# A change to a kernel

A Trainium2 kernel in raw Bass. Each change is traced through the code before it is run; then its result is given, and at the end why.

## The inputs

From the reference program:

~~~python
kernel_name = 'mk_gnn_preln_d2_gnn_r8_2a121a'
~~~

The reference program's inputs, by name, type and shape:

~~~text
x: float32 [1250, 512]
src: int32 [40000]
dst: int32 [40000]
edge_attr_64: float32 [40000, 64]
edge_weight: float32 [40000]
L0_gnn_W1: float32 [1088, 512]
L0_gnn_b1: float32 [512]
L0_gnn_W2: float32 [512, 512]
L0_gnn_b2: float32 [512]
L0_gnn_W3: float32 [1024, 512]
L0_gnn_b3: float32 [512]
L0_gnn_W4: float32 [512, 512]
L0_gnn_b4: float32 [512]
L0_gnn_gamma: float32 [512]
L0_gnn_beta: float32 [512]
L1_gnn_U: float32 [512, 64]
L1_gnn_s: float32 [64]
L1_gnn_Vt: float32 [64, 512]
L1_gnn_bias: float32 [512]
~~~

## The kernel

This version passes the check below. Parts that the changes do not touch are left out, as marked.

~~~python
import concourse.bass as bass
from concourse import mybir
from concourse.alu_op_type import AluOpType as ALU
from contextlib import ExitStack
F32 = mybir.dt.float32
F32R = mybir.dt.float32r
I32 = mybir.dt.int32
ACT = mybir.ActivationFunctionType
AX = mybir.AxisListType
P = 128
H = 512
KC = H // P
N = 1250
NCH = -(-N // P)
NP = NCH * P
NTAIL = N - (NCH - 1) * P
E = 40000
SUB = 4
G = SUB * P
NG = -(-E // G)
FULL = E // G
ETAIL = E - FULL * G
ED = 64
R = 64
WIN = 32
LN_EPS = 1e-5
XMAX = 20.0
SQ = 2.0 ** 32
# ... lines 29 to 34 stand in the diff
Q = 4
QC = NP // Q
HALFN = NP // 2
EQ = 8
EC = NP // EQ
EWIN = 16
KEYS = EQ * EWIN
HSUB = SUB // 2
# ... lines 43 to 47 left out
class At:
    def __init__(self, reg, const):
        self.reg, self.const = reg, const
    def __add__(self, n):
        return At(self.reg, self.const + n)
    def val(self, mult=1, add=0):
        c = self.const * mult + add
        return c if self.reg is None else self.reg * (2 * SUB * mult) + c
# ... lines 56 to 67 left out
    def has(self, n):
        return self.reg is not None or 0 <= self.const < n
# ... lines 70 to 111 left out
class Chain:
# ... lines 113 to 134 left out
    def done(self, steps, times=1):
# ... lines 136 to 139 left out
        self.sem, self.n = sem, 0
# ... lines 141 to 144 left out
def gnn_two_layers(nc, x, src_idx, dst_rows, src_cols, dst_cols, eaT, ew_cols, W1, b1, W2, b2, W3, b3, W4, b4,
# ... lines 146 to 148 left out
    def sem(name):
        assert name not in names
        names.add(name)
        return ctx.enter_context(nc.semaphore(name))
# ... lines 153 to 163 left out
    def row_bcast(ap, n, parts):
        return ap.rearrange("(a n) -> a n", a=1).to_broadcast([parts, n])
    A_d = dram("A_tab", (NP, H))
    Bh_d = dram("Bh_tab", (NP, H))
    Bl_d = dram("Bl_tab", (NP, H))
    agg_d = dram("agg_tab", (NP, H))
    Sh_d = dram("Sh_tab", (NP, R))
    Sl_d = dram("Sl_tab", (NP, R))
    win_d = dram("win_tab", (NG, 4))
    M_d = dram("M_tab", (NP * EQ, EC))
    with ctx:
        pst, sb, _ = scope()
        ctx.enter_context(pst)
        ident = sb("ident", [P, P])
# ... lines 178 to 182 left out
        nTh = sb("nTh", [P, KC, NP], F32R)
        nTl = sb("nTl", [P, KC, NP], F32R)
# ... lines 185 to 187 left out
        with st:
            VV = sb_late("VV", [P, H])
# ... lines 190 to 194 left out
        with st:
            w1h = sb_early("w1h", [P, 2 * KC, H], F32R)
# ... lines 197 to 202 left out
        with st:
            ta = [sb_early(f"ta{i}", [P, H]) for i in range(2)]
# ... lines 205 to 225 left out
        def load_v3(e):
# ... lines 227 to 246 left out
        est, sb, _ = scope()
        base_b = sb("base_b", [P, NG, 4])
        base_i = sb("base_i", [1, 3 * NG], I32)
        W2h = sb("W2h", [P, KC, H], F32R)
        W2raw, W2l = twice(sb, "W2l", [P, KC, H])
        b2b = sb("b2b", [P, H])
        iota_q = sb("iota_q", [P, EC])
        iota_k = sb("iota_k", [P, KEYS])
        scol8 = sb("scol8", [P, NG * SUB])
# ... lines 256 to 261 stand in the diff
        db = [sb(f"db{i}", [64, G], I32) for i in range(2)]
        q_z = sem("q_z")
        q_in = [sem(f"e_in{i}") for i in range(2)]
        q_ix = [sem(f"e_ix{i}") for i in range(2)]
# ... lines 266 to 271 stand in the diff
            link(e.tensor_scalar(t, t, -0.5, 1.5, ALU.mult, ALU.add))
            link(e.tensor_tensor(r, r, t, ALU.mult))
        st, sb1, ps1 = scope()
        with st:
            xs = sb1("xs", [P, NCH, H])
            hs = xs
            w1raw, w1l = twice(sb1, "w1l", [P, 2 * KC, H])
            wcraw = sb1("wcraw", [P, H])
            b1b = sb1("b1b", [P, H])
            dsti = sb1("dsti", [NG, G], I32)
            dcoli = sb1("dcoli", [P, NG * SUB], I32)
# ... lines 283 to 288 left out
            span = sb1("span", [NG, 3])
            far = sb1("far", [1, 4])
            iota_i = sb1("iota_i", [P, WIN], I32)
            iota_qi = sb1("iota_qi", [P, EC], I32)
            iop_i = sb1("iop_i", [P, 1], I32)
            stats = sb1("stats", [P, NCH, 6])
            mv = sb1("mv", [P, NCH, 2])
            var = sb1("var", [P, NCH])
            lnv = sb1("lnv", [P, NCH])
# ... lines 298 to 304 stand in the diff
            q_x = [sem(f"q_x{i}") for i in range(2)]
            q_dst = sem("q_dst")
# ... lines 307 to 309 left out
            q_b1 = sem("q_b1")
            q_b2 = sem("q_b2")
            q_win = sem("q_win")
            q_winb = sem("q_winb")
            q_sa = [sem(f"q_sa{i}") for i in range(2)]
            q_sb = [sem(f"q_sb{i}") for i in range(2)]
            c_g = Line(sem("c_g"))
            c_v = Line(sem("c_v"))
            c_a = sem("c_a")
            c_hT = sem("c_hT")
            c_tr = sem("c_tr")
            c_hi = sem("c_hi")
            c_lo = sem("c_lo")
            c_A = sem("c_A")
            c_B = sem("c_B")
            c_ta = sem("c_ta")
            c_tb = sem("c_tb")
            c_pad = sem("c_pad")
            v = {}
            with nc.Block() as blk:
                def store_b(e, c):
                    i = c % 2
                    if c == 0:
                        e.wait_ge(q_b1, 16)
                    e.wait_ge(c_B, c + 1)
                    if c >= 2:
                        e.wait_ge(q_sb[i], 32 * (c // 2))
                    e.tensor_tensor(tb[i][:], pB[i][:, :], b1b[:], ALU.add).then_inc(c_tb, 1)
                    e.wait_ge(c_tb, 3 * c + 1)
                    e.tensor_copy(tbh[i][:], tb[i][:]).then_inc(c_tb, 1)
                    e.wait_ge(c_tb, 3 * c + 2)
                    e.tensor_tensor(tbl[i][:], tb[i][:], tbh[i][:], ALU.subtract).then_inc(c_tb, 1)
                def evac(e, c):
                    i = c % 2
                    e.wait_ge(c_tr, c + 1)
# ... lines 345 to 348 left out
                def store_a(e, c):
                    i = c % 2
                    e.wait_ge(c_A, c + 1)
                    if c >= 2:
                        e.wait_ge(q_sa[i], 16 * (c // 2))
                    e.activation(ta[i][:], pA[i][:, :], ACT.Copy).then_inc(c_ta, 1)
                @blk.vector
                def _(e):
                    def link(ins):
                        c_v.inc(ins)
                        e.wait_ge(c_v.sem, c_v.n)
                    def later():
                        e.wait_ge(c_v.sem, c_v.n)
                    def variances(i):
                        c0, c1 = BATCH[i]
                        e.wait_ge(q_x[i], (16, 32)[i])
                        for c in range(c0, c1):
                            c_v.inc(e.bn_stats(stats[:, c, :], xs[:, c, :]))
                        later()
                        for c in range(c0, c1):
                            c_v.inc(e.bn_aggr(mv[:, c, :], stats[:, c, :]))
                        later()
                        link(e.tensor_scalar(var[:, c0:c1], mv[:, c0:c1, 1], LN_EPS, None, ALU.add))
                        v["var", i] = c_v.n
                    def scales(i):
                        c0, c1 = BATCH[i]
                        e.wait_ge(c_a, 2 * i + 2)
                        newton(e, link, var[:, c0:c1], rstd[:, c0:c1], tmp[:, c0:c1])
                        link(e.scalar_tensor_tensor(nmr[:, c0:c1], mv[:, c0:c1, 0], -1.0, rstd[:, c0:c1],
                                                    ALU.mult, ALU.mult))
                        v["rstd", i] = c_v.n
                    def split_w1(i):
                        k = slice(i * KC, (i + 1) * KC)
                        e.wait_ge(q_w1[i], 16)
                        link(e.tensor_copy(w1h[:, k, :], w1raw[:, k, :]))
                        link(e.tensor_tensor(w1l[:, k, :], w1raw[:, k, :], w1h[:, k, :], ALU.subtract))
                        v["w1", i] = c_v.n
                    def windows():
# ... lines 387 to 399 left out
                    def iotas():
# ... lines 401 to 407 left out
                    def w2_hi():
# ... lines 409 to 413 left out
                    def w2_lo():
# ... lines 415 to 417 left out
                    def bases():
                        e.wait_ge(q_winb, 16)
                        ints = base_i[0:1, :].rearrange("a (g k) -> a g k", k=3)
                        c_v.inc(e.tensor_copy(ints[:, :, 0:1], base_b[0:1, :, 0:1]))
                        c_v.inc(e.tensor_copy(ints[:, :, 1:3], base_b[0:1, :, 2:4]))
                        c_v.inc(e.tensor_reduce(far[0:1, 2:3], base_b[0:1, :, 1], AX.X, ALU.max))
                        for b, g in enumerate(EARLY):
                            link(e.tensor_reduce(far[0:1, b:b + 1], base_b[0:1, g:NG, 0], AX.X, ALU.min))
                            link(e.tensor_scalar(far[0:1, b:b + 1], far[0:1, b:b + 1], float(BLK[b + 1][0] * P), float(NP),
                                                 ALU.is_lt, ALU.mult))
                        link(e.tensor_reduce(far[0:1, 3:4], far[0:1, 0:3], AX.X, ALU.max))
                        c_v.inc(e.tensor_copy(wide_i[0:1, :], far[0:1, 3:4]))
                        link(e.tensor_tensor(drel[:].rearrange("p (g s) -> p g s", s=SUB),
                                                dcol[:].rearrange("p (g s) -> p g s", s=SUB),
                                                base_b[:, :, 0:1].to_broadcast([P, NG, SUB]), ALU.subtract))
                        link(e.tensor_tensor(kcol[:].rearrange("p (g h s) -> p g h s", h=2, s=HSUB),
                                                dcol[:].rearrange("p (g h s) -> p g h s", h=2, s=HSUB),
                                                base_b[:, :, 2:4].rearrange("p g (h s) -> p g h s", s=1)
                                                .to_broadcast([P, NG, 2, HSUB]), ALU.subtract))
                        c_v.inc(e.scalar_tensor_tensor(kcol[:], kcol[:], float(EQ), rem[:], ALU.mult, ALU.add))
                    def columns():
                        e.wait_ge(q_col, 32)
                        c_v.inc(e.tensor_copy(wcol_hl[:, :, 0], wcol[:]))
                        link(e.tensor_copy(scolf[:], scoli[:]))
                        link(e.tensor_scalar(scoli[:], scolf[:], float(-(-2 ** 19 // EC)), None, ALU.mult))
                        link(e.tensor_scalar(scoli[:], scoli[:], 19, None, ALU.arith_shift_right))
# ... lines 444 to 451 stand in the diff
                    split_w1(0)
                    for c in range(NCH):
                        i = c % 2
# ... lines 455 to 465 stand in the diff
                    c_g.inc(e.iota(iota_i[:], pattern=[[1, WIN]], base=0, channel_multiplier=0))
                    c_g.inc(e.iota(iop_i[:], pattern=[[0, 1]], base=0, channel_multiplier=1))
                    e.wait_ge(c_g.sem, 1)
                    c_g.inc(e.affine_select(out=ident[:], in_=ident[:], compare_op=ALU.not_equal, fill=1.0,
                                            base=0, pattern=[[-1, P]], channel_multiplier=1))
# ... lines 471 to 484 stand in the diff
                    for t in range(SUB):
# ... lines 486 to 491 stand in the diff
                    for c in range(NCH):
                        for i in range(2):
                            c0, c1 = BATCH[i]
                            if c == max(c0 - 1, 0):
                                e.wait_ge(c_v.sem, v["var", i])
# ... lines 497 to 499 left out
                            if c == c0:
                                e.wait_ge(c_v.sem, v["rstd", i])
# ... lines 502 to 505 left out
                    evac(e, NCH - 1)
                    store_a(e, NCH - 1)
# ... lines 508 to 529 stand in the diff
                            e.wait_ge(c_lo, c - 1)
                        for k in range(KC):
# ... lines 532 to 539 stand in the diff
                        e.dma_start(w1raw[:, i * KC:(i + 1) * KC, :],
                                    W1[i * H:(i + 1) * H, :].rearrange("(c p) n -> p c n", p=P)).then_inc(q_w1[i], 16)
                    xv = x[0:(NCH - 1) * P, :].rearrange("(c p) n -> p c n", p=P)
# ... lines 543 to 583 stand in the diff
                        e.wait_ge(q_sb[i], 32 * (NCH // 2))
        e_narrow, e_general, node, c_general, final = (Work() for _ in range(5))
        with est:
            edge_narrow(e_narrow, scope, sem, locals())
            edge_general(e_general, scope, sem, locals())
        xst, sb, _ = scope()
        with xst:
            x1 = sb("x1", [P, NCH, H])
            S = sb("S", [P, NCH, R])
# ... lines 593 to 600 left out
def edge_narrow(work, scope, sem, k):
    ident, iota_w, iota_p, base_b, base_i, drel = (k[n] for n in ("ident", "iota_w", "iota_p", "base_b", "base_i", "drel"))
    W2h, W2l, b2b, eaW2, eaW1 = (k[n] for n in ("W2h", "W2l", "b2b", "eaW2", "eaW1"))
    iota_q, iota_k, scol8, kcol, wcol_hl, q_z, M_d = (
# ... lines 605 to 611 stand in the diff
    ACT_MSG = 1
    DVE_PRE = 4
    DVE_MSG = 2
    SEG_LAG = 3
    PREP_AHEAD = (9, 8, 6)
# ... lines 617 to 622 left out
    ADJ_AHEAD = 1
# ... lines 624 to 629 left out
    PRES = 4 * NG
    MSGS = 4 * FULL + 1
    assert (LOOP1 - LOOP0) % 8 == 0 and G * FULL + ETAIL == E and 0 < ETAIL <= P
    st, sb, ps = scope()
    with st:
# ... lines 635 to 647 left out
        bm = [ps(f"bm{i}") for i in range(4)]
        bs = ps("bs")
        q_win = [sem(f"e_win{i}") for i in range(2)]
# ... lines 651 to 657 left out
        a_pre = sem("a_pre")
# ... lines 659 to 664 left out
        v_bias = sem("v_bias")
        a_ev = sem("a_ev")
        v_adj = sem("v_adj")
# ... lines 668 to 674 stand in the diff
            if not (isinstance(val, int) and val < 1):
                e.wait_ge(s, val)
        @work.on("sync")
        def _(e):
            def loads(u):
                p, n = u.par, ETAIL if tail(u) else G
                if u.reg is not None or u.const >= 2 * SUB:
                    wait(e, q_ga[p], u.pair(64, 0))
                    e.dma_start(idx[p][:], src_idx[bass.ds(u.group(), 1), :, :].rearrange("a p s -> (a p) s"))\
                     .then_inc(q_ix[p], 16)
                    wait(e, s_ealow, u.group(1, -1))
                    for a, b in HALF:
                        e.dma_start(ea[p][a:b, 0:n], eaT[:, bass.ds(u.group(G), n)]).then_inc(q_in[p], 16)
                    e.dma_start(db[p][:, 0:n], dst_rows[bass.ds(u.group(), 1), 0:n].to_broadcast([64, n]))\
                     .then_inc(q_in[p], 16)
                b = e.value_load(base_i[0:1, bass.ds(u.group(3), 1)], min_val=0, max_val=NP - WIN)
                wait(e, s_pre, u.val(1, -4))
                e.dma_start(eaW1[p][0:32, :].bitcast(F32), Bh_d[bass.ds(b, WIN), :]).then_inc(q_win[p], 16)
                e.dma_start(eaW1[p][32:64, :].bitcast(F32), Bl_d[bass.ds(b, WIN), :]).then_inc(q_win[p], 16)
                e.wait_ge(s_prep, u.group(2, 1))
                e.dma_start(M1[p][64:128, 0:n].bitcast(F32), M2[p][64:128, 0:n].bitcast(F32)).then_inc(q_win[p], 16)
# ... lines 696 to 708 left out
        def _(e):
            def gather(u, ts):
                p, r = u.par, ETAIL if tail(u) else P
                if 0 in ts:
                    e.wait_ge(q_ix[p], u.pair(16, 16))
                    wait(e, s_pre, u.val(1, -4))
                e.sem_inc(s_go, 1)
                for t in ts:
                    e.indirect_dma_start(out=xg[p][0:r, t, :].bitcast(F32), out_offset=None, in_=A_d,
                                         in_offset=bass.IndirectOffsetOnAxis(ap=idx[p][0:r, t:t + 1], axis=0))\
# ... lines 719 to 725 stand in the diff
                e.tensor_tensor(hTl[p][:, j, 0:w], tp[u.const % 2][:, 0:w], hTh[p][:, j, 0:w], ALU.subtract)\
                 .then_inc(g_pre, 1)
            def base(u):
                return e.value_load(base_i[0:1, bass.ds(u.group(3), 1)], min_val=0, max_val=NP - WIN)
            def accumulate(u, a, b):
                if a == 0:
                    e.wait_ge(s_ev, u.group(1, 1))
                wait(e, q_acc, u.group(16 * ACCS, 16 * a))
# ... lines 734 to 737 left out
            def adjacency(u, half):
# ... lines 739 to 741 left out
                wait(e, q_adj, u.group(32, 16 * half))
# ... lines 743 to 746 left out
            def step(s):
                if (s + DVE_PRE).has(PRES):
                    low(s + DVE_PRE)
                if s.j in GATHER_AHEAD:
                    ahead, ts = GATHER_AHEAD[s.j]
                    u = s + ahead
                    first = u.reg is None and u.const < SUB
                    if u.reg is None and u.const == 4 * FULL:
                        ts = tuple(t for t in ts if t == 0)
                    if ts and u.has(MSGS) and not first:
                        gather(u, ts)
# ... lines 758 to 771 stand in the diff
            held = [None]
            slots(e, FIRST, LOOP0, LOOP1, LAST, step)
# ... lines 774 to 780 left out
        def _(e):
            def pre(u):
                j, p, w, bank = u.j, u.par, ETAIL if tail(u) else G, bp[u.const % 2]
                wait(e, v_pre, u.val(2, 1 - 2 * BACK))
                if j == 0:
                    n = 16 if tail(u) else 64
                    e.wait_ge(q_ga[p], u.pair(64, n))
                    e.wait_ge(q_win[p], u.pair(48, 48))
                    e.wait_ge(s_ealow, u.group(1, 1))
                for t in range(SUB if w == G else 1):
                    r = min(P, w)
                    e.matmul(bank[:, t * P:t * P + r].bitcast(F32R), xg[p][0:r, t, j * P:(j + 1) * P], ident_r[0:r, 0:r],
                             start=t == 0, stop=False, is_transpose=True, skip_group_check=True)
                e.matmul(bank[:, 0:w], eaW1[p][:, j * P:(j + 1) * P], M1[p][:, 0:w], start=False, stop=False,
                         skip_group_check=True)
                e.matmul(bank[:, 0:w], eaW2[:, j * P:(j + 1) * P], M2[p][:, 0:w], start=False, stop=True,
# ... lines 797 to 803 stand in the diff
                        e.wait_ge(g_pre, u.val(1, c + 1))
                    for a, w in ((hTh, W2h), (hTl, W2h), (hTh, W2l)):
                        last = e.matmul(bank[0:r, :], a[p][:, c, j * P:j * P + r], w[:, c, :], start=False,
                                        stop=c == KC - 1 and w is W2l, skip_group_check=True)
                last.then_inc(s_msg, 1)
            def adjacency(u):
                i, r, half = u.const % 2, ETAIL if tail(u) else P, pm[:, u.j // HSUB * EC:(u.j // HSUB + 1) * EC]
                if u.j == 0:
                    wait(e, a_adj, u.group())
                e.wait_ge(v_adj, u.val(2, 2))
# ... lines 814 to 816 left out
            def seg(u):
                p, last, r = u.par, tail(u), ETAIL if tail(u) else P
                n = 1 if last else SUB
                first = u + (1 - n)
                e.wait_ge(v_msg, u.val(1, 1))
                e.wait_ge(s_oh, u.group(1, 1))
                wait(e, s_ev, u.group())
# ... lines 824 to 827 left out
            def step(s):
                if (s + PRE_AHEAD).has(PRES):
                    pre(s + PRE_AHEAD)
                if s.has(MSGS):
                    msg(s)
                    adjacency(s)
                q = s + -SEG_LAG
                if (q.j == SUB - 1 and q.has(4 * FULL)) or (q.reg is None and q.const == 4 * FULL):
# ... lines 836 to 843 stand in the diff
            e.wait_ge(v_msg, MSGS)
            e.wait_ge(a_adj, NG)
        @work.on("scalar")
        def _(e):
            def pre_chain(u, k):
                w = ETAIL if tail(u) else G
                t = rp[u.const % 2][:, 0:w]
                if k == 0:
                    wait(e, v_pre, u.val(2, 1 - 4))
                    e.wait_ge(s_pre, u.val(1, 1))
                    e.activation(t, bp[u.const % 2][:, 0:w], ACT.Exp, bias=LNSQ).then_inc(a_pre, 1)
                elif k == 2:
# ... lines 856 to 862 stand in the diff
                t = rm[m.const % 2][0:r, :]
                if k == 0:
                    wait(e, v_msg, m.val(1, -1))
                    e.wait_ge(s_msg, m.val(1, 1))
                    e.activation(t, bm[m.j][0:r, :], ACT.Exp).then_inc(a_msg, 1)
                    return
                e.wait_ge(a_msg, m.val(4, k))
# ... lines 870 to 875 left out
            def adjacency(u):
                e.wait_ge(s_adj, u.val(1, 1 if tail(u) else SUB))
                wait(e, q_adj, u.group(32, -32))
                n = EC if tail(u) else 2 * EC
                e.activation(mev[u.par][:, 0:n], pm[:, 0:n], ACT.Copy).then_inc(a_adj, 1)
            def evac(u):
                e.wait_ge(s_seg, u.group(1, 1))
                wait(e, q_acc, u.group(16 * ACCS, -16 * ACCS))
# ... lines 884 to 889 stand in the diff
                    if not pre and m.has(MSGS):
                        msg_chain(m, k)
                    if not pre and k == 0 and g.j == 0 and g.has(MSGS):
# ... lines 893 to 898 stand in the diff
            def prep(u, k):
                p, n, gs = u.par, ETAIL if tail(u) else G, bass.ds(u.group(), 1)
                if k == 0:
                    e.wait_ge(q_in[p], u.pair(48, 48))
                    wait(e, s_pre, u.val(1, -4))
                    e.tensor_copy(M2[p][:, 0:n], ea[p][:, 0:n]).then_inc(s_prep, 1)
# ... lines 905 to 911 left out
            def onehot(u):
                n = 1 if tail(u) else SUB
                wait(e, s_seg, u.group(1, -1))
                e.tensor_tensor(oh[u.par][:, 0:n, :],
                                iota_w[:].rearrange("p (s w) -> p s w", s=1).to_broadcast([P, n, WIN]),
                                drel[:, bass.ds(u.val(), n)].rearrange("p (s w) -> p s w", w=1).to_broadcast([P, n, WIN]),
                                ALU.is_equal).then_inc(s_oh, 1)
# ... lines 919 to 931 stand in the diff
                    return
                e.wait_ge(v_pre, u.val(2, 1))
                if j == 0:
                    wait(e, s_msg, u.val(1, -4))
                e.tensor_copy(hTh[p][:, j, 0:w], t).then_inc(v_pre, 1)
            def msg(m):
                r = ETAIL if tail(m) else P
                wait(e, s_seg, m.group(1, -1))
                e.wait_ge(a_msg, m.val(4, 4))
                e.scalar_tensor_tensor(tm[m.const % MBUF][0:r, :], rm[m.const % 2][0:r, :], 1.0, bm[m.j][0:r, :],
                                       ALU.subtract, ALU.mult).then_inc(v_msg, 1)
            def bias(m):
                e.wait_ge(v_msg, m.val(1, 1))
                e.tensor_copy(bm[m.j][:, :], b2b[:]).then_inc(v_bias, 1)
            def adjacency(u):
                i, r, c = u.const % 2, ETAIL if tail(u) else P, bass.ds(u.val(), 1)
                wait(e, s_adj, u.val(1, -1))
                e.tensor_scalar(so[i][0:r, :], iota_q[0:r, :], scol8[0:r, c], None, ALU.is_equal).then_inc(v_adj, 1)
                e.scalar_tensor_tensor(khl[i][0:r, :, :],
# ... lines 951 to 953 left out
                                       .to_broadcast([r, 2, KEYS]), ALU.is_equal, ALU.mult).then_inc(v_adj, 1)
            def evac(u):
                n = ACCS * WIN
                if tail(u):
                    e.wait_ge(s_seg, u.group(1, 1))
                    wait(e, q_acc, u.group(16 * ACCS, -16 * ACCS))
                    e.tensor_copy(ev[u.par][0:WIN, :], bs[0:WIN, :]).then_inc(s_ev, 1)
                    return
                e.wait_ge(a_ev, u.group(1, 1))
# ... lines 963 to 978 stand in the diff
                    bias(f)
                if m.has(MSGS):
                    msg(m)
                h = s + -ONE_LAG
                if h.j == 0 and h.has(MSGS):
                    onehot(h)
                q = s + -(EV_LAG + 2)
                if q.j == 0 and q.has(MSGS):
                    evac(q)
                if s.reg is None and s.const == MSGS - 3:
                    split_w3x(e)
            slots(e, FIRST, LOOP0, LOOP1, LAST, step)
def edge_general(work, scope, sem, k):
    A_d, Bh_d, Bl_d, agg_d, eaT, src_cols, dst_cols, W1, W2, b2, dcol, ident, row_bcast = (
        k[n] for n in ("A_d", "Bh_d", "Bl_d", "agg_d", "eaT", "src_cols", "dst_cols", "W1", "W2", "b2", "dcol",
# ... lines 994 to 1000 stand in the diff
        idx = sb("g_idx", [P, 2], I32)
        xa = sb("g_xa", [P, H])
        xb = sb("g_xb", [P, 2, H])
        ea = sb("g_ea", [ED, P])
        we = sb("g_we", [ED, H])
        w2 = sb("g_w2", [P, KC, H])
        b2b = sb("g_b2b", [P, H])
# ... lines 1008 to 1037 left out
        def subtile(i, r):
            def copy_idx(e, s):
                e.tensor_copy(idx[:], idx_all[:, :, bass.ds(i, 1)].rearrange("p a b -> p (a b)")).then_inc(s, 1)
            def gather(e, s):
                for dst, tab, col in ((xa[0:r, :], A_d, 0), (xb[0:r, 0, :], Bh_d, 1), (xb[0:r, 1, :], Bl_d, 1)):
                    e.indirect_dma_start(out=dst, out_offset=None, in_=tab, in_offset=bass.IndirectOffsetOnAxis(
                        ap=idx[0:r, col:col + 1], axis=0)).then_inc(s, 16)
            def load_ea(e, s):
                e.dma_start(ea[:, 0:r], eaT[:, bass.ds(i * P, r)]).then_inc(s, 16)
            def transposes(e, s):
                for c in range(KC):
                    last = e.transpose(pT[:, c * P:(c + 1) * P], t[:, c * P:(c + 1) * P], ident[:])
                last.then_inc(s, 1)
            def messages(e, s):
                for c in range(KC):
                    last = e.matmul(px[:, :], tT[:, c, :], w2[:, c, :], start=c == 0, stop=c == KC - 1)
                last.then_inc(s, 1)
            def products(half):
                def step(e, s):
                    for n in range(NCH // 2):
                        c = half * (NCH // 2) + n
                        last = e.matmul(pa[n][:, :], oh[0:r, c * P:(c + 1) * P], t[0:r, :], start=True, stop=True)
                    last.then_inc(s, 1)
# ... lines 1061 to 1094 left out
        def _(e):
            e.dma_start(idx_all[:, 0, :], src_cols).then_inc(q_k, 16)
            e.dma_start(idx_all[:, 1, :], dst_cols).then_inc(q_k, 16)
            e.dma_start(we[:], W1[2 * H:2 * H + ED, :]).then_inc(q_k, 16)
            e.dma_start(w2[:], W2.rearrange("(c p) n -> p c n", p=P)).then_inc(q_k, 16)
            e.dma_start(b2b[:], row_bcast(b2, H, P)).then_inc(q_k, 16)
            load_w3(e)
# ... lines 1102 to 1108 stand in the diff
            load_ag(e, 0)
        @work.on("gpsimd")
        def _(e):
# ... lines 1112 to 1128 left out
def node_stage(work, scope, sem, k):
    ident, iota_p, nTh, nTl, x1, S, sel, ag, q_ag = (
        k[n] for n in ("ident", "iota_p", "nTh", "nTl", "x1", "S", "sel", "ag", "q_ag"))
    x, b3, b4, W3, W4, rstd0, nmr0, M_d, Mb, VV, bhl, sums = (
        k[n] for n in ("x", "b3", "b4", "W3", "W4", "rstd", "nmr", "M_d", "Mb", "VV", "bhl", "sums"))
    gamma, beta, U, sv, Vt, bias, row_bcast, newton = (
# ... lines 1135 to 1139 left out
    st, sb, _ = scope()
    with st:
# ... lines 1142 to 1205 left out
        XB = [xb, xb1, ag[:, 0:2, :]]
# ... lines 1207 to 1256 left out
        def _(e):
# ... lines 1258 to 1262 left out
            def rows(row, parts, n):
# ... lines 1264 to 1381 left out
        def _(e):
# ... lines 1383 to 1428 left out
            def variance(kind, p):
                for c in (2 * p, 2 * p + 1):
                    last = mark(e.bn_aggr(mv[:, kind, c, :], stats[:, kind, c, :]))
# ... lines 1432 to 1438 left out
            def add_out(c):
# ... lines 1440 to 1444 left out
                last = mark(e.bn_stats(stats[:, 0, c, :], x1[:, c, :]))
# ... lines 1446 to 1448 left out
            def first_norm(p):
                refine(0, p)
                done = {}
# ... lines 1452 to 1461 left out
                for c in (2 * p, 2 * p + 1):
                    e.wait_ge(s_v, done[c])
                    last = mark(e.bn_stats(stats[:, 1, c, :], x1[:, c, :]))
# ... lines 1465 to 1538 left out
        def _(e):
            def agg_T(b, half):
                if half == 0:
                    e.wait_ge(q_ag[b], 16)
                for i in (2 * half, 2 * half + 1):
# ... lines 1544 to 1546 left out
                    for f in range(KC):
                        last = e.transpose(pt[c % 2][:, f * P:(f + 1) * P], ag[:, i, f * P:(f + 1) * P], ident[:])
# ... lines 1549 to 1563 left out
            def out_pair(p):
                if p == 0:
                    e.wait_ge(s_w4l, 1)
                for c in (2 * p, 2 * p + 1):
# ... lines 1568 to 1573 left out
                    for f in range(KC):
# ... lines 1575 to 1577 left out
                        for a, w in ((uh, W4h), (ul, W4h), (uh, W4l)):
                            last = e.matmul(po[c % 2][:, :], a, w[:, f, :], start=m == 0, stop=m == 3 * KC - 1)
                            m += 1
                    last.then_inc(s_o, 1)
            def h2_T(p):
                for c in (2 * p, 2 * p + 1):
# ... lines 1584 to 1589 left out
                    for f in range(KC):
                        last = e.transpose(pt[c % 2][:, f * P:(f + 1) * P], XB[b][:, i, f * P:(f + 1) * P], ident[:])
# ... lines 1592 to 1608 left out
            def conv_pair(p):
                if p == 0:
                    e.wait_ge(s_Sv, 4)
                for c in (2 * p, 2 * p + 1):
                    e.wait_ge(q_m[c], 16)
                    e.wait_ge(s_Sv, c + 1)
                    M = M_at(c)
# ... lines 1616 to 1666 left out
    S, Sh_d, Sl_d, src_cols, dst_cols, ew_cols, sums, s_sum = (
        k[n] for n in ("S", "Sh_d", "Sl_d", "src_cols", "dst_cols", "ew_cols", "sums", "s_sum"))
    st, sb, ps = scope()
# ... lines 1670 to 1679 left out
        idx = sb("h_idx", [P, 1], I32)
# ... lines 1681 to 1855 left out
        "src_idx": groups(src).transpose(0, 2, 1),
        "dst_rows": groups(dst).reshape(NG, G),
        "src_cols": groups(src).reshape(NG * SUB, P).T,
        "dst_cols": groups(dst).reshape(NG * SUB, P).T,
# ... lines 1860 to 1873 left out
~~~

## The check

Each version is built for the chip and then run in the instruction-level simulator with its race detector on. The run must end, and the outputs must be finite and agree with the reference within bounds. A version can fail by a data race, a semaphore race, a deadlock, NaN or inf, wrong values, a read of memory that it has not written, or a refusal by the build. The simulator fills memory that was never written with NaN and refuses most reads of bytes that still belong to an earlier tile.

## Change 1, to the kernel above

~~~diff
--- before.py
+++ after.py
@@ -29,6 +29,7 @@
 LNSQ = 32 * 0.6931471805599453
 HALF = [(0, 64), (64, 128)]
 ZERO_DMAS = 5
+M_EARLY = 6
 BATCH = [(0, 5), (5, NCH)]
 NBLK = [(0, 512), (512, 512), (1024, 256)]
 NPAIR = N // 2 + 1
@@ -256,6 +257,7 @@
         kcol = sb("kcol", [P, NG * SUB])
         wcol_hl = sb("wcol_hl", [P, NG * SUB, 2], F32R)
         xg = [sb("xg0", [P, SUB, H], F32R), xg1]
+        zero = sb("zero", [P, H])
         ident_r = sb("ident_r", [P, P], F32R)
         idx = [sb(f"idx{i}", [P, SUB], I32) for i in range(2)]
         ea = [sb(f"ea{i}", [P, G]) for i in range(2)]
@@ -266,6 +268,13 @@
         q_ga = [sem(f"e_ga{i}") for i in range(2)]
         eaW2 = sb("eaW2", [P, H], F32R)
         eaW1 = [sb(f"eaW1_{i}", [P, H], F32R) for i in range(2)]
+        def zero_agg(e, i):
+            e.dma_start(agg_d[i * NP // ZERO_DMAS:(i + 1) * NP // ZERO_DMAS, :].rearrange("(p c) n -> p c n", p=P),
+                        zero[:].rearrange("p (c n) -> p c n", c=1).to_broadcast([P, 2, H])).then_inc(q_z, 16)
+        def zero_m(e, i, landed):
+            e.dma_start(M_d[i * P * EQ:(i + 1) * P * EQ, :].rearrange("(p r b) n -> p r (b n)", p=P, b=2),
+                        zero[:, 0:2 * EC].rearrange("p (r n) -> p r n", r=1).to_broadcast([P, EQ // 2, 2 * EC]))\
+             .then_inc(landed, 16)
         def newton(e, link, var, r, t):
             link(e.tensor_tensor(t, r, r, ALU.mult))
             link(e.tensor_tensor(t, t, var, ALU.mult))
@@ -298,7 +307,7 @@
             tmp = sb1("tmp", [P, NCH])
             tbh = [sb1(f"tbh{i}", [P, H], F32R) for i in range(2)]
             tbl = [sb1(f"tbl{i}", [P, H], F32R) for i in range(2)]
-            zero = sb1("zero", [P, 1, H])
+            ps1("spare")
             pT = [ps1(f"pT{i}") for i in range(2)]
             pA = [ps1(f"pA{i}") for i in range(2)]
             pB = [ps1(f"pB{i}") for i in range(2)]
@@ -444,8 +453,8 @@
                         link(e.tensor_copy(rem[:], scoli[:]))
                         c_v.inc(e.scalar_tensor_tensor(scol8[:], rem[:], -float(EC), scolf[:], ALU.mult, ALU.add))
                         c_v.inc(e.tensor_tensor(wcol_hl[:, :, 1], wcol[:], wcol_hl[:, :, 0], ALU.subtract))
-                    between = {0: [lambda: split_w1(1)], 1: [lambda: variances(1)], 2: [windows],
-                               3: [lambda: scales(1), iotas], 4: [w2_hi], 5: [w2_lo], 6: [columns, bases]}
+                    between = {1: [lambda: variances(1)], 2: [windows], 3: [lambda: scales(1), iotas],
+                               5: [lambda: split_w1(1)], 6: [w2_hi], 7: [w2_lo], 8: [columns]}
                     e.memset(xs[:, NCH - 1, :], 0.0).then_inc(c_pad, 1)
                     variances(0)
                     scales(0)
@@ -455,11 +464,12 @@
                         e.wait_ge(c_hi, c + 1)
                         e.tensor_tensor(nTl[:, :, c * P:(c + 1) * P], pT[i][:, :].rearrange("p (k n) -> p k n", k=KC),
                                         nTh[:, :, c * P:(c + 1) * P], ALU.subtract).then_inc(c_lo, 1)
-                        if c >= 1:
-                            store_b(e, c - 1)
                         for work in between.get(c, ()):
                             work()
-                    store_b(e, NCH - 1)
+                    store_b(e, 0)
+                    bases()
+                    for c in range(1, NCH):
+                        store_b(e, c)
                 @blk.gpsimd
                 def _(e):
                     c_g.inc(e.memset(ident[:], 0.0))
@@ -471,14 +481,12 @@
                     c_g.inc(e.iota(iota_qi[:], pattern=[[1, EC]], base=0, channel_multiplier=0))
                     c_g.inc(e.memset(zero[:], 0.0))
                     e.wait_ge(c_g.sem, 6)
-                    e.wait_ge(c_tr, 3)
                     for i in range(ZERO_DMAS):
-                        e.dma_start(agg_d[i * NP // ZERO_DMAS:(i + 1) * NP // ZERO_DMAS, :]
-                                    .rearrange("(p c) n -> p c n", p=P), zero[:, :, 0:H].to_broadcast([P, 2, H]))\
-                         .then_inc(q_z, 16)
-                    for i in range(NCH):
-                        e.dma_start(M_d[i * P * EQ:(i + 1) * P * EQ, :].rearrange("(p r b) n -> p r (b n)", p=P, b=2),
-                                    zero[:, :, 0:2 * EC].to_broadcast([P, EQ // 2, 2 * EC])).then_inc(q_z, 16)
+                        e.wait_ge(c_tr, i + 3)
+                        zero_agg(e, i)
+                    for i in range(2):
+                        e.wait_ge(c_tr, ZERO_DMAS + i + 3)
+                        zero_m(e, i, q_z)
                     e.wait_ge(q_ix[0], 16)
                     for i in range(2):
                         e.wait_ge(q_sa[i], 16 * (NCH // 2))
@@ -486,6 +494,9 @@
                         e.indirect_dma_start(out=xg[0][:, t, :].bitcast(F32), out_offset=None, in_=A_d,
                                              in_offset=bass.IndirectOffsetOnAxis(ap=idx[0][:, t:t + 1], axis=0))\
                          .then_inc(q_ga[0], 16)
+                    for i in range(2, M_EARLY):
+                        e.wait_ge(c_B, 2 * i)
+                        zero_m(e, i, q_z)
                 @blk.scalar
                 def _(e):
                     e.preload_act_table_set("natural_log_exp_and_others")
@@ -508,22 +519,25 @@
                 @blk.tensor
                 def _(e):
                     e.wait_ge(c_g.sem, 4)
-                    def tables(c):
-                        i = c % 2
+                    def table(c, half, bank):
+                        n = 0
+                        if c == 0:
+                            e.wait_ge(c_v.sem, v["w1", half])
+                        for k in range(KC):
+                            for a, w in ((nTh, w1h), (nTl, w1h), (nTh, w1l)):
+                                last = e.matmul(bank[:, :], a[:, k, c * P:(c + 1) * P], w[:, half * KC + k, :],
+                                                start=n == 0, stop=n == 3 * KC - 1)
+                                n += 1
+                        return last
+                    def table_a(c):
                         e.wait_ge(c_lo, c + 1)
                         if c >= 2:
                             e.wait_ge(c_ta, c - 1)
+                        table(c, 0, pA[c % 2]).then_inc(c_A, 1)
+                    def table_b(c):
+                        if c >= 2:
                             e.wait_ge(c_tb, 3 * (c - 2) + 1)
-                        for half, bank, done in ((0, pA[i], c_A), (1, pB[i], c_B)):
-                            n = 0
-                            if c == 0:
-                                e.wait_ge(c_v.sem, v["w1", half])
-                            for k in range(KC):
-                                for a, w in ((nTh, w1h), (nTl, w1h), (nTh, w1l)):
-                                    last = e.matmul(bank[:, :], a[:, k, c * P:(c + 1) * P], w[:, half * KC + k, :],
-                                                    start=n == 0, stop=n == 3 * KC - 1)
-                                    n += 1
-                            last.then_inc(done, 1)
+                        table(c, 1, pB[c % 2]).then_inc(c_B, 1)
                     for c in range(NCH):
                         e.wait_ge(c_hT, c + 1)
                         if c >= 2:
@@ -532,8 +546,10 @@
                             last = e.transpose(pT[c % 2][:, k * P:(k + 1) * P], hs[:, c, k * P:(k + 1) * P], ident[:])
                         last.then_inc(c_tr, 1)
                         if c >= 1:
-                            tables(c - 1)
-                    tables(NCH - 1)
+                            table_a(c - 1)
+                    table_a(NCH - 1)
+                    for c in range(NCH):
+                        table_b(c)
                 @blk.sync
                 def _(e):
                     def w1_half(i):
@@ -543,41 +559,38 @@
                     half = BATCH[0][1]
                     e.dma_start(xs[:, 0:half, :], xv[:, 0:half, :]).then_inc(q_x[0], 16)
                     w1_half(0)
-                    w1_half(1)
-                    e.dma_start(b1b[:], row_bcast(b1, H, P)).then_inc(q_b1, 16)
                     e.dma_start(xs[:, half:NCH - 1, :], xv[:, half:NCH - 1, :]).then_inc(q_x[1], 16)
                     e.wait_ge(c_pad, 1)
                     e.dma_start(xs[0:NTAIL, NCH - 1, :], x[(NCH - 1) * P:N, :]).then_inc(q_x[1], 16)
+                    e.dma_start(dsti[:], dst_rows).then_inc(q_dst, 16)
+                    e.dma_start(dcoli[:], dst_cols).then_inc(q_dst, 16)
+                    w1_half(1)
                     for a, b in HALF:
                         e.dma_start(wcraw[a:b, :], W1[2 * H:2 * H + ED, :]).then_inc(q_w2, 16)
                     e.dma_start(W2raw[:], W2.rearrange("(c p) n -> p c n", p=P)).then_inc(q_w2, 16)
-                    e.dma_start(b2b[:], row_bcast(b2, H, P)).then_inc(q_b2, 16)
-                    e.dma_start(dsti[:], dst_rows).then_inc(q_dst, 16)
-                    e.dma_start(dcoli[:], dst_cols).then_inc(q_dst, 16)
                     e.dma_start(scoli[:], src_cols).then_inc(q_col, 16)
                     e.dma_start(wcol[:], ew_cols).then_inc(q_col, 16)
-                    def store_tables(c):
-                        i = c % 2
-                        rows = slice(c * P, (c + 1) * P)
+                    e.dma_start(b1b[:], row_bcast(b1, H, P)).then_inc(q_b1, 16)
+                    e.dma_start(b2b[:], row_bcast(b2, H, P)).then_inc(q_b2, 16)
+                    for c in range(NCH):
                         e.wait_ge(c_ta, c + 1)
-                        e.dma_start(A_d[rows, :], ta[i][:]).then_inc(q_sa[i], 16)
-                        e.wait_ge(c_tb, 3 * c + 3)
-                        e.dma_start(Bh_d[rows, :], tbh[i][:].bitcast(F32)).then_inc(q_sb[i], 16)
-                        e.dma_start(Bl_d[rows, :], tbl[i][:].bitcast(F32)).then_inc(q_sb[i], 16)
-                    for c in range(NCH):
-                        store_tables(c)
+                        e.dma_start(A_d[c * P:(c + 1) * P, :], ta[c % 2][:]).then_inc(q_sa[c % 2], 16)
                         if c == 3:
                             e.wait_ge(c_v.sem, v["win"])
                             e.dma_start(win_d, win[:]).then_inc(q_win, 16)
-                            e.wait_ge(q_win, 16)
-                            e.dma_start(base_b[:].rearrange("p g a -> p (g a)"),
-                                        row_bcast(win_d.rearrange("g a -> (g a)"), 4 * NG, P)).then_inc(q_winb, 16)
-                        if c == 7:
-                            for i in range(2):
-                                e.dma_start(idx[i][:], src_idx[i, :, :]).then_inc(q_ix[i], 16)
-                                for a, b in HALF:
-                                    e.dma_start(ea[i][a:b, :], eaT[:, i * G:(i + 1) * G]).then_inc(q_in[i], 16)
-                                e.dma_start(db[i][:], dst_rows[i:i + 1, :].to_broadcast([64, G])).then_inc(q_in[i], 16)
+                    e.wait_ge(q_win, 16)
+                    e.dma_start(base_b[:].rearrange("p g a -> p (g a)"),
+                                row_bcast(win_d.rearrange("g a -> (g a)"), 4 * NG, P)).then_inc(q_winb, 16)
+                    for i in range(2):
+                        e.dma_start(idx[i][:], src_idx[i, :, :]).then_inc(q_ix[i], 16)
+                        for a, b in HALF:
+                            e.dma_start(ea[i][a:b, :], eaT[:, i * G:(i + 1) * G]).then_inc(q_in[i], 16)
+                        e.dma_start(db[i][:], dst_rows[i:i + 1, :].to_broadcast([64, G])).then_inc(q_in[i], 16)
+                    for c in range(NCH):
+                        rows = slice(c * P, (c + 1) * P)
+                        e.wait_ge(c_tb, 3 * c + 3)
+                        e.dma_start(Bh_d[rows, :], tbh[c % 2][:].bitcast(F32)).then_inc(q_sb[c % 2], 16)
+                        e.dma_start(Bl_d[rows, :], tbl[c % 2][:].bitcast(F32)).then_inc(q_sb[c % 2], 16)
                     e.wait_ge(q_b2, 16)
                     for i in range(2):
                         e.wait_ge(q_sa[i], 16 * (NCH // 2))
@@ -605,7 +618,7 @@
         k[n] for n in ("iota_q", "iota_k", "scol8", "kcol", "wcol_hl", "q_z", "M_d"))
     ident_r, ev, mev, load_w3, load_ag, split_w3x, xpart, s_fin, s_agg = (
         k[n] for n in ("ident_r", "ev", "mev", "load_w3", "load_ag", "split_w3x", "xpart", "s_fin", "s_agg"))
-    load_v3 = k["load_v3"]
+    load_v3, zero_m = k["load_v3"], k["zero_m"]
     xg, idx, ea, db, q_in, q_ix, q_ga = (k[n] for n in ("xg", "idx", "ea", "db", "q_in", "q_ix", "q_ga"))
     A_d, Bh_d, Bl_d, agg_d, eaT, src_idx, dst_rows = (k[n] for n in ("A_d", "Bh_d", "Bl_d", "agg_d", "eaT", "src_idx", "dst_rows"))
     PRE_AHEAD = 5
@@ -668,7 +681,13 @@
         s_adj = sem("e_adj")
         a_adj = sem("a_adj")
         q_adj = sem("e_adjq")
+        q_zlate = sem("e_zlate")
         s_ev = sem("e_ev")
+        def exps(u, k):
+            done = {0: 0, 2: 1, 3: 2}[k]
+            if u.reg is None and u.const < SUB:
+                return u.const // 2 * 6 + 2 * done + u.const % 2 + 1
+            return u.val(3, done + 1)
         def tail(u):
             return u.reg is None and u.const >= 4 * FULL
         def wait(e, s, val):
@@ -719,7 +738,7 @@
                      .then_inc(q_ga[p], 16)
             def low(u):
                 w, p, j = ETAIL if tail(u) else G, u.par, u.j
-                if u.reg is None and u.const < DVE_PRE - ADJ_AHEAD:
+                if u.reg is None and u.const < SUB:
                     e.wait_ge(v_pre, u.val(2, 2))
                 else:
                     e.wait_ge(v_adj, u.val(2, 2 * (ADJ_AHEAD - DVE_PRE + 1)))
@@ -758,14 +777,15 @@
                 q = s + -ACC_LAG
                 if q.j == 1 and q.has(4 * FULL):
                     if q.reg is None and q.const == 1:
-                        e.wait_ge(q_z, 16 * (ZERO_DMAS + NCH))
+                        e.wait_ge(q_z, 16 * (ZERO_DMAS + M_EARLY))
                     held[0] = base(q)
                     accumulate(q, 0, held[0])
                 if s.j in ADJ_LAG:
                     lag, half = ADJ_LAG[s.j]
                     if (s + -lag).has(4 * FULL):
                         if half == 0 and s.reg is None and s.const == lag:
-                            e.wait_ge(q_z, 16 * (ZERO_DMAS + NCH))
+                            e.wait_ge(q_z, 16 * (ZERO_DMAS + M_EARLY))
+                            e.wait_ge(q_zlate, 16 * (NCH - M_EARLY))
                         adjacency(s + -lag, half)
                 if q.j == 3 and q.has(4 * FULL):
                     accumulate(q, 1, held[0])
@@ -797,7 +817,7 @@
                          skip_group_check=True).then_inc(s_pre, 1)
             def msg(u):
                 j, p, r = u.j, u.par, ETAIL if tail(u) else P
-                wait(e, v_bias, u.val(1, -3))
+                e.wait_ge(v_bias, u.val(1, 1))
                 bank = bm[j]
                 for c in range(KC):
                     if j == 0:
@@ -836,8 +856,6 @@
                     seg(q)
                 if s.reg is None and s.const in (MSGS, MSGS + 1):
                     xpart(e, 0, s.const - MSGS)
-            for j in range(SUB):
-                e.matmul(bm[j][:, :], ident[:], b2b[:], start=True, stop=True)
             slots(e, FIRST, LOOP0, LOOP1, LAST, step)
             e.wait_ge(s_seg, NG)
             e.sem_inc(s_fin, 1)
@@ -856,7 +874,7 @@
                     e.wait_ge(v_sq, u.val(1, 1))
                     e.activation(t, t, ACT.Ln, bias=1.0, scale=0.5 / (SQ * SQ)).then_inc(a_pre, 1)
                 elif k == 3:
-                    e.wait_ge(a_pre, u.val(3, 2))
+                    e.wait_ge(a_pre, exps(u, 2))
                     e.activation(t, t, ACT.Exp, scale=-1.0).then_inc(a_pre, 1)
             def msg_chain(m, k):
                 r = ETAIL if tail(m) else P
@@ -884,6 +902,12 @@
                 e.activation(ev[u.par][:], bs[0:ACCS * WIN, :], ACT.Copy).then_inc(a_ev, 1)
             def step(s):
                 u, m, q, g = s + PRE_AHEAD, s + -ACT_MSG, s + -EV_LAG, s + -ADJ_EV_LAG
+                if u.reg is None and 0 <= u.const < SUB:
+                    if u.const % 2 == 0:
+                        for k in (0, 2, 3):
+                            pre_chain(u, k)
+                            pre_chain(u + 1, k)
+                    return
                 for pre, k in ((1, 0), (0, 0), (0, 1), (1, 2), (0, 2), (1, 3), (0, 3)):
                     if pre and u.has(PRES):
                         pre_chain(u, k)
@@ -893,6 +917,8 @@
                         adjacency(g)
                     if not pre and k == 0 and q.j == 0 and q.has(4 * FULL):
                         evac(q)
+            for i in range(M_EARLY, NCH):
+                zero_m(e, i, q_zlate)
             slots(e, FIRST, LOOP0, LOOP1, LAST, step)
         @work.on("vector")
         def _(e):
@@ -919,13 +945,13 @@
             def square(u):
                 w = ETAIL if tail(u) else G
                 t = rp[u.const % 2][:, 0:w]
-                e.wait_ge(a_pre, u.val(3, 1))
+                e.wait_ge(a_pre, exps(u, 0))
                 e.scalar_tensor_tensor(t, t, 2.0 * SQ, t, ALU.add, ALU.mult).then_inc(v_sq, 1)
             def pre(u, k):
                 w, p, j = ETAIL if tail(u) else G, u.par, u.j
                 t = tp[u.const % 2][:, 0:w]
                 if k == 0:
-                    e.wait_ge(a_pre, u.val(3, 3))
+                    e.wait_ge(a_pre, exps(u, 3))
                     wait(e, g_pre, u.val(1, -1))
                     e.scalar_tensor_tensor(t, rp[u.const % 2][:, 0:w], 1.0, bp[u.const % 2][:, 0:w],
                                            ALU.subtract, ALU.mult).then_inc(v_pre, 1)
@@ -963,16 +989,30 @@
                 e.tensor_tensor(ev[u.par][:], bs[n:2 * n, :], ev[u.par][:], ALU.add).then_inc(s_ev, 1)
             def step(s):
                 u, m, v, f = s + DVE_PRE, s + -DVE_MSG, s + PRE_AHEAD, s + -(DVE_MSG + 1)
-                if u.has(PRES):
-                    pre(u, 0)
-                if v.has(PRES):
-                    square(v)
-                if u.has(PRES):
-                    pre(u, 1)
+                if v.reg is None and v.const <= SUB:
+                    if v.const in (0, 2):
+                        square(v)
+                        square(v + 1)
+                    if v.const in (1, 3):
+                        for w in (v + -1, v):
+                            pre(w, 0)
+                            pre(w, 1)
+                    if v.const == SUB:
+                        square(v)
+                else:
+                    if u.has(PRES):
+                        pre(u, 0)
+                    if v.has(PRES):
+                        square(v)
+                    if u.has(PRES):
+                        pre(u, 1)
                 for k in range(3):
                     g = s + PREP_AHEAD[k]
                     if g.j == 0 and g.has(4 * NG):
                         prep(g, k)
+                if s.reg is None and s.const == -PREP_AHEAD[2]:
+                    for j in range(SUB):
+                        e.tensor_copy(bm[j][:, :], b2b[:]).then_inc(v_bias, 1)
                 if (s + ADJ_AHEAD).has(MSGS):
                     adjacency(s + ADJ_AHEAD)
                 if f.has(MSGS - SUB):
@@ -994,7 +1034,7 @@
                        "ident", "row_bcast"))
     q_z, load_w3, load_ag, split_w3x, xpart, s_fin, s_agg = (
         k[n] for n in ("q_z", "load_w3", "load_ag", "split_w3x", "xpart", "s_fin", "s_agg"))
-    load_v3 = k["load_v3"]
+    load_v3, zero_m = k["load_v3"], k["zero_m"]
     st, sb, ps = scope()
     with st:
         idx_all = sb("g_idx_all", [P, 2, NG * SUB], I32)
@@ -1102,7 +1142,7 @@
             load_v3(e)
             program("sync", e)
             e.wait_ge(chain.s, chain.n)
-            e.wait_ge(q_z, 16 * (ZERO_DMAS + NCH))
+            e.wait_ge(q_z, 16 * (ZERO_DMAS + M_EARLY))
             e.dma_start(agg_d.rearrange("(c p) n -> p c n", p=P), agg[:]).then_inc(q_agg, 16)
             e.wait_ge(q_agg, 16)
             e.sem_inc(s_out, 1)
~~~

### Trace

1. Hunks in order.
- `M_EARLY = 6`.
- `zero` becomes an `est` tile `[P, H]`, and the helpers `zero_agg` and `zero_m` are added.
- The setup tile `zero` gives way to the PSUM tile `spare`.
- `between` is reordered; `store_b` and `bases` move behind the chunk loop.
- The GpSimd zero stores are paced by `c_tr` and `c_B`.
- PE `tables` is split into `table_a` and `table_b`.
- Sync loads and stores are reordered.
- Narrow stage: `q_zlate`, `exps`, a new condition in `low`, new `q_z` counts, a new `v_bias` threshold, and the PE bias matmuls dropped.
- Scalar and Vector get a paired prologue; Scalar issues the late zero stores; Vector seeds `bm`.
- General stage: the `q_z` count, and an import of `zero_m`.

2. `zero`. GpSimd writes it by `c_g.inc(e.memset(zero[:], 0.0))` and waits `c_g.sem` at 6 before any store. The Scalar stores run in the later narrow stage, in the same `est` scope, so the tile still holds zeros. `zero[:, 0:2 * EC]` is 320 of 512 columns. Setup keeps the same total; the edge stage grows by 2 KiB, and its total cannot be formed from the printed lines.

3. Zero counts. On `q_z`: 5 `zero_agg`, `zero_m` 0 and 1, then 2 to 5, so 11 DMAs and 176. The waits ask for `16 * (5 + 6)` = 176. On `q_zlate`: i = 6 to 9, 64; the wait asks `16 * (10 - 6)` = 64. Both are full totals, as the Trainium skill asks of DMAs sharing a semaphore. Could an adjacency accumulate touch M rows before block 9 is zero? The first half-0 adjacency waits for both counts, as it did for one before.

4. GpSimd in setup. Waits on `c_tr` run 3 to 7, then 8 and 9, of 10 possible. `c_B` waits are 4, 6, 8, 10, of 10. The gathers between them wait for `q_sa` 80 each and `q_ix[0]`, both issued by sync before its `c_tb` waits. No printed setup wait depends on these zero stores, so no cycle forms.

5. Vector, PE and sync in setup.
- PE: `table_a(0)` waits w1 half 0, made before the loop. `table_a(9)` needs `c_lo` 10, from Vector's last trip. `table_b(0)` needs w1 half 1, made at trip 5.
- Vector: `store_b(0)` waits `c_B` 1, which now arrives. `bases` waits `q_winb`; sync issues that DMA after all ten A stores, which need `c_ta` 10, from Scalar and `table_a(9)`, neither of which needs a later Vector step. Then `store_b(1)` and so on.
- Reuse of `pB`: `table_b(2)` waits `c_tb` 1 and `table_b(9)` waits 22, both the reads of the same bank. `pA` keeps `c_ta, c - 1`.
- Reuse of `tbh`: `store_b(2)` waits `q_sb[0]` 32, both stores of chunk 0; sync issues them at `c_tb` 3.

6. Dependencies of the moved work. `bases` reads `rem`, written by a linked copy in `columns` at trip 8, and `dcol` after `windows` at trip 2. `variances(1)` at trip 1 needs `q_x[1]` 32, whose loads follow only `c_pad`. `windows` needs the `dsti` and `dcoli` loads, now issued before w1 half 1. The scalar side asks for var 1 at c = 4, after Vector's trip 1. Nothing is read ahead of its writer.

7. `a_pre` numbering. Scalar issues for u = 0, 1: k0, k0, k2, k2, k3, k3, giving 1 to 6. `exps(0, k)` gives 1, 3, 5 and `exps(1, k)` gives 2, 4, 6. For u = 2: 7, 9, 11; for u = 3: 8, 10, 12. At u = 4, `u.val(3, 1)` is 13, the next count. Counts agree.

8. Does the paired prologue deadlock? Vector has v = s + 5.
- v = 0: squares 0 and 1 wait 1 and 2. Scalar's k0 of 1 needs `s_pre` 2; PE `pre(1)` waits on no `v_pre` count, taking `BACK` as 2 for two banks (its line is left out).
- v = 1: pres 0 and 1 give `v_pre` 4.
- v = 2: squares 2 and 3; Scalar waits `v_pre` 1 and 3, already met.
- v = 3: pre 2 needs `g_pre` 1 and pre 3 needs 2, that is `low(0)` and `low(1)`, which need `v_pre` 2 and 4, already met. The GpSimd gather timing is left out; a group-2 gather would need `s_pre` 4, reached with `v_pre` 3.
- v = 4: only square 4, waiting 13; Scalar's k0 of 4 needs `v_pre` 5, from pre(2, 0).
- v = 5: pre 4 and square 5, the regular order.

No cycle.

9. `low`. For u = 3 it now waits `v_pre` 8, exactly its own copy. For u = 4 it waits `v_adj` 4, from adjacency 1 at s = 0, which Vector issues after `pre(4, 1)` at v = 5. Covered. Slots: `tp[u % 2]` is guarded by `g_pre` u - 1. `rp` is guarded by `v_pre` 2u - 3.

10. Bias counts. Four seed copies give 4, and bias(f) gives 5 + f. `msg(0)` waits 1, `msg(4)` waits 5 = bias(0). The last message, `MSGS - 1`, waits `MSGS` = 4 + (MSGS - 4). The seeds come at s = -6, before Vector needs any message. `b2b` landed under sync's `q_b2` wait.

11. Accumulation onto a Vector seed. The Trainium skill's PSUM page says Vector writes neither set nor clear `has_written`, and a matmul without `first_mm` overwrites where the bit is clear. The dropped PE matmuls had set those bits. Are they still set on `bm`? With `spare`, setup takes bank 0 spare, 1-2 `pT`, 3-4 `pA`, 5-6 `pB`. Narrow has two `bp` and `pm` plus four `bm` and `bs`, eight banks. With the first three placed ahead of `bm`, `bm` is 3 to 6: exactly `pA` and `pB`, whose matmuls wrote all 128 partitions × 512 columns and left every bit set. Were `pm` placed behind, `bm` would be 2 to 5, with bank 2 filled by fp32 transposes. The allocation lines are left out; of the two placements, only the first puts all of `bm` on banks that full 512-column matmuls wrote. Without `spare`, bank 6 would have been unwritten.

12. Bank conflicts on the seed: `msg(j)` waits `v_bias` j + 1, so PE cannot enter a bank while Vector copies into it.

13. General stage. M blocks 6 to 9 are zeroed only by narrow Scalar code; no printed general line calls `zero_m`. Node reads M by `q_m`. Only a wide input could meet this, and windows of 32 rows for about 79 groups over 1250 nodes suggest narrow drawn edges; whether the node stage uses M after a general run is left out.

14. Weighing. No certain fault emerged. The riskiest new access is the `start=False` matmul onto Vector-seeded `bm`; the line closing it is `ps1("spare")`, which aligns those banks with fully written ones. Remaining doubts are the edge-stage space and a wide input. The forecast is a pass.

Verdict before the run: it passes the check (chance of passing: 82 in 100).

### Result

The version passed the check.

## Why change 1 passed

A near version deadlocked:

~~~text
DeadlockException: Deadlock detected!
simulate(): machine quiescent with 42 timeline(s) still parked — deadlock:
  core 0 I-1119: parked on SemWait { wait: SyncWait { sync_type: semaphore, id: 155, ant_name: Some("v_pre"), wait_mode: sem_ge_imm, wait_value: Some(2), wait_reg: None }, receive_overhead_ns: 35 }
  core 0 I-2179: parked on SemWait { wait: SyncWait { sync_type: semaphore, id: 153, ant_name: Some("v_sq"), wait_mode: sem_ge_imm, wait_value: Some(2), wait_reg: None }, receive_overhead_ns: 8 }
[cut]
~~~

From that version to this one:

~~~diff
--- before.py
+++ after.py
@@ -684,4 +684,9 @@
         q_zlate = sem("e_zlate")
         s_ev = sem("e_ev")
+        def exps(u, k):
+            done = {0: 0, 2: 1, 3: 2}[k]
+            if u.reg is None and u.const < SUB:
+                return u.const // 2 * 6 + 2 * done + u.const % 2 + 1
+            return u.val(3, done + 1)
         def tail(u):
             return u.reg is None and u.const >= 4 * FULL
@@ -870,5 +875,5 @@
                     e.activation(t, t, ACT.Ln, bias=1.0, scale=0.5 / (SQ * SQ)).then_inc(a_pre, 1)
                 elif k == 3:
-                    e.wait_ge(a_pre, u.val(3, 2))
+                    e.wait_ge(a_pre, exps(u, 2))
                     e.activation(t, t, ACT.Exp, scale=-1.0).then_inc(a_pre, 1)
             def msg_chain(m, k):
@@ -941,5 +946,5 @@
                 w = ETAIL if tail(u) else G
                 t = rp[u.const % 2][:, 0:w]
-                e.wait_ge(a_pre, u.val(3, 1))
+                e.wait_ge(a_pre, exps(u, 0))
                 e.scalar_tensor_tensor(t, t, 2.0 * SQ, t, ALU.add, ALU.mult).then_inc(v_sq, 1)
             def pre(u, k):
@@ -947,5 +952,5 @@
                 t = tp[u.const % 2][:, 0:w]
                 if k == 0:
-                    e.wait_ge(a_pre, u.val(3, 3))
+                    e.wait_ge(a_pre, exps(u, 3))
                     wait(e, g_pre, u.val(1, -1))
                     e.scalar_tensor_tensor(t, rp[u.const % 2][:, 0:w], 1.0, bp[u.const % 2][:, 0:w],
~~~

The place most easily broken is the paired Scalar prologue. For u = 0 and 1 it issues k0, k0, k2, k2, k3, k3, so `a_pre` no longer rises three per u. `exps` gives the new positions: 1, 3, 5 for u = 0; 2, 4, 6 for u = 1; 7, 9, 11 and 8, 10, 12 for u = 2 and 3. From u = 4, `u.val(3, done + 1)` starts at 13, the next count.

The near version kept the old counts. `square(1)` waited `u.val(3, 1)` = 4, but after k0, k0 and k2 of u = 0 `a_pre` stands at 3. The fourth increment is k2 of u = 1, which waits `v_sq` 2, the increment of `square(1)`. That is a cycle between Scalar and Vector. The message shows the wait on `v_sq` 2, and a wait on `v_pre` 2, likely GpSimd's `low(0)`, whose value comes from `pre(0, 1)`, placed behind the stuck square. Vector's own parked wait is likely among the cut lines. With `exps(1, 0)` = 2, `square(1)` runs after the two k0 steps.

The deciding rule comes from the code: a wait must ask for at least the producer's position in its actual issue order, and for no count whose increment itself waits for the waiting instruction. Before this change the order was one u at a time, so 3u + 1 was right.

On a chip. No chip run of this version is shown, and a pass in the simulator leaves that open.

The trace in hindsight. Step 7 decided it, with step 8: it counted `a_pre` in the new order, giving 2 for the first exp of u = 1, where the old formula gives 4. 

Step 8 took `BACK` as 2 and left the gather timing open; steps 11 and 13 rest on left-out lines too: where `bp`, `pm` and `bm` are placed, and what the node stage does after a general run. The pass settles that the edge stage fits, and for the simulator that the prologue ends and that the seeded banks gave acceptable values on this input. Step 11's "bank 6 would have been unwritten" without `spare` is not run, and a wide input is not shown to have been run.

To carry over. When a prologue interleaves two iterations on one engine, recount every wait on its semaphore from the new issue order, and check that the first count of the regular order follows on.
